# A change to a kernel

A Trainium2 kernel in raw Bass. Each change is traced through the code before it is run; then its result is given, and at the end why.

## The inputs

From the reference program:

~~~python
kernel_name = 'mk_decoder_preln_d1_seqx_r2_550fe2'
~~~

The reference program's inputs, by name, type and shape:

~~~text
x: float32 [16, 224, 512]
ctx_512: float32 [16, 750, 256]
L0_attn_Wq: float32 [512, 512]
L0_attn_Wk: float32 [512, 512]
L0_attn_Wo: float32 [512, 512]
L0_attn_U_b: float32 [512, 128]
L0_attn_V_b: float32 [512, 128]
L0_attn_W_b: float32 [512, 128]
L0_attn_bias_b: float32 [512]
L0_attn_U_t: float32 [512, 128]
L0_attn_V_t: float32 [512, 128]
L0_attn_W_t: float32 [512, 128]
L0_attn_X_t: float32 [512, 128]
L0_attn_bias_t: float32 [512]
L0_attn_alpha: float32 []
L0_xattn_Wq: float32 [512, 512]
L0_xattn_Wkv: float32 [1024, 256]
L0_xattn_Wo: float32 [512, 512]
L0_ffn_gate_w: float32 [32, 512]
L0_ffn_gate_b: float32 [32]
L0_ffn_w1: float32 [32, 513, 2048]
L0_ffn_w2: float32 [32, 2049, 512]
~~~

## The kernel

This version passes the check below. Parts that the changes do not touch are left out, as marked.

~~~python
from contextlib import ExitStack
import concourse.bass as bass
from concourse import mybir
F32 = mybir.dt.float32
F32R = mybir.dt.float32r
ALU = mybir.AluOpType
ACT = mybir.ActivationFunctionType
AX = mybir.AxisListType
P = 128
BANK = 512
TOPK = 8
EPS = 1e-5
# ... lines 13 to 44 left out
def build(nc, x, ctx_in, aWq, aWk, aWo, U_b, V_b, W_b, bias_b, U_t, V_t, W_t, X_t, bias_t, alpha,
          xWq, xWkv, xWo, gate_w, gate_b, w1, w2, out):
    B, T, D = x.shape
    _, S, DC = ctx_in.shape
    R = V_b.shape[1]
    E, _, H = w1.shape
# ... lines 51 to 53 left out
    KD, KC = D // P, DC // P
    TT = T // 2
    SK = 125
    NK = S // SK
    SC = (0, 376, S)
    G = KD
    LAST = B - 1
# ... lines 61 to 78 left out
    def before(job, kind, b):
# ... lines 80 to 85 left out
        if kind == "tail":
# ... lines 87 to 89 left out
    es = ExitStack()
    with es:
        def sem(name):
            return es.enter_context(nc.semaphore(name))
        def sb(stack, name, shape, dt=F32):
            return stack.enter_context(nc.sbuf_tensor(name, shape, dt))
# ... lines 96 to 104 stand in the diff
        HC = H // BANK
        HT = BANK // P
        chunk_in = [sem(f"chunk_in{i}") for i in range(SLOTS)]
        ones = sb(es, "ones", [P, T])
        small = sb(es, "small", [P, 3, 2])
        halves, minus, eps_tile = small[:, 0, :], small[:, 1, :], small[:, 2, :]
        relay = sb(es, "relay", [1, 8])
        bias_row = sb(es, "bias_row", [TT, D])
        wo_T = sb(es, "wo_T", [P, KD, D])
        gate_T = sb(es, "gate_T", [P, KD, E])
        gate_bias = sb(es, "gate_bias", [E, 1])
# ... lines 116 to 118 left out
        def inside(name, rows, shape, dt=F32):
            n = 4
            for d in shape:
                n *= d
            filled[0] += -(-n // 32) * 32
            return sb(home, name, [rows] + shape, dt)
        def end_slot():
            rest = -filled[0] % (8 * H) // 4
            if rest:
                inside(f"rest{filled[0] // (8 * H)}", P, [rest])
        in_q = inside("in_q", P, [KD, 2 * R])
# ... lines 130 to 150 stand in the diff
        q_lo = inside("q_lo", P, [T], F32R)
        end_slot()
        x_loaded = sem("x_loaded")
        ctx_loaded = sem("ctx_loaded")
        with ExitStack() as st:
            n_aq = sb(st, "n_aq", [P, KD, D])
            n_ak = sb(st, "n_ak", [P, KD, D])
            n_ao = sb(st, "n_ao", [P, KD, D])
            n_xq = sb(st, "n_xq", [P, KD, D])
            n_xo = sb(st, "n_xo", [P, KD, D])
# ... lines 161 to 164 left out
            ao_T = sb(st, "ao_T", [P, KD, D])
# ... lines 166 to 173 left out
            s_out = sem("s_out")
# ... lines 175 to 179 left out
            loads = [("xq", n_xq[:], rows(xWq)), ("ao", n_ao[:], rows(aWo)),
# ... lines 181 to 187 left out
                     ("bb", bcol[:, 0, :], bias_b.rearrange("(k p) -> p k", p=P)),
# ... lines 189 to 191 left out
            flips = []
            needs = {}
            for name, src, dst in (("xq", n_xq, wq_T), ("ao", n_ao, ao_T), ("xo", n_xo, wo_T)):
                needs[len(flips)] = name
# ... lines 196 to 206 stand in the diff
                def _(sp):
                    for name, dst, src in loads:
                        with nc.allow_non_contiguous_dma("bias columns"):
                            sp.dma_start(dst, src).then_inc(loaded[name], 16)
                    sp.dma_start(x_in[:], x[0, :, :].rearrange("(p t) d -> p t d", p=TT)
                                 ).then_inc(x_loaded, 16)
                    sp.dma_start(ctx_nat[:], ctx_in[0, :, :].rearrange("(k p) d -> p k d", p=SK)
# ... lines 214 to 217 left out
                def _(pool):
                    nc.gpsimd.memset(ident[:], 0.0).then_inc(s_iz, 1)
                    pool.wait_ge(s_iz, 1)
                    nc.gpsimd.affine_select(out=ident[:], in_=ident[:], compare_op=ALU.not_equal,
# ... lines 222 to 228 left out
                def _(pe):
                    pe.wait_ge(s_id, 1)
                    n = 0
                    for group in flips:
                        if n in needs:
# ... lines 234 to 245 stand in the diff
                                                   n_gate[:, kd * P:(kd + 1) * P],
                                                   ident[0:E, 0:E])
                    last.then_inc(s_full, 1)
                    n += 1
                    for names, w, v in ((("aq", "vb", "vt"), n_aq, vv), (("ak", "wb", "wt"), n_ak, ww)):
                        for name in names:
# ... lines 252 to 257 stand in the diff
                                                        start=(k == 0), stop=(k == KD - 1))
                            last.then_inc(s_full, 1)
                            n += 1
# ... lines 261 to 272 stand in the diff
                                                start=(k == 0), stop=(k == KD - 1))
# ... lines 274 to 279 stand in the diff
                                                   inv_count[:].rearrange("p (n t) -> p t n", t=2)[:, t, :],
                                                   ident[:])
# ... lines 282 to 284 left out
                def _(act):
                    n = 0
                    for group in flips:
                        act.wait_ge(s_full, n + 1)
                        nc.scalar.copy(group[0][1], bank[n % 8][:]).then_inc(s_out, 1)
                        n += 1
                    act.wait_ge(s_full, n + 1)
                    nc.scalar.copy(gate_T[:].rearrange("p k e -> p (k e)"),
                                   bank[n % 8][:, 0:KD * E]).then_inc(s_out, 1)
                    n += 1
                    for dst in (in_q, in_k):
                        for m in range(KD):
                            act.wait_ge(s_full, n + 1)
                            nc.scalar.copy(dst[:, m, :], bank[n % 8][:, 0:2 * R]).then_inc(s_out, 1)
                            n += 1
                    act.wait_ge(s_full, n + 1)
                    nc.scalar.copy(mix_out[:, 0, :], bank[n % 8][:]).then_inc(s_out, 1)
# ... lines 302 to 304 left out
                    nc.scalar.mul(mix_out[:, 1, :], bank[n % 8][:], al[:, 0:1]).then_inc(s_out, 1)
                    n += 1
                    act.wait_ge(s_full, n + 1)
                    nc.scalar.copy(bias_row[:], bank[n % 8][0:TT, :]).then_inc(s_out, 1)
                    n += 1
                    act.wait_ge(s_full, n + 1)
                    nc.scalar.copy(inv_col[:], bank[n % 8][0:TT, 0:2 * P].rearrange(
                        "p (t n) -> p t n", t=2)[:, :, 0]).then_inc(s_out, 1)
                @block.vector
                def _(dve):
                    nc.vector.memset(ones[:], 1.0).then_inc(s_one, 1)
                    dve.wait_ge(s_one, 1)
                    nc.vector.tensor_tensor_scan(inv_count[:], ones[:], ones[:], 0.0, ALU.mult,
# ... lines 318 to 323 stand in the diff
                                            ALU.mult).then_inc(s_bias, 1)
                    dve.wait_ge(s_bias, 1)
# ... lines 326 to 330 left out
        def load_chunk(sp, e, q, slot):
            n = 2 * H
            if q < 2:
                src = w1[bass.ds(e, 1), 0:D1, :].rearrange("o (p k) n -> p (o k n)", p=P)
# ... lines 335 to 343 left out
        for i in range(G):
# ... lines 345 to 348 left out
            if i == 3:
                max_hi = inside("max_hi", 8, [TT], F32R)
# ... lines 351 to 353 left out
        ring = sb(es, "ring", [P, SLOTS, 2 * H])
        lay = ExitStack()
        x1 = sb(lay, "x1", [TT, 2, D])
        x1_kept = sb(lay, "x1_kept", [TT, 2, D])
        x2 = sb(lay, "x2", [TT, 2, D])
        xh = sb(lay, "xh", [TT, 2, D])
        xr = x2
        stats = sb(lay, "stats", [TT, 3, 2, 6])
        mean_var = sb(lay, "mean_var", [TT, 3, 2, 2])
        rstd = sb(lay, "rstd", [TT, 3, 2])
        shift = sb(lay, "shift", [TT, 3, 2])
# ... lines 365 to 374 stand in the diff
        logits = sb(lay, "logits", [E, T])
# ... lines 376 to 393 stand in the diff
        k_ready = sem("k_ready")
        v_ready = sem("v_ready")
# ... lines 396 to 400 left out
        mt_ready = sem("mt_ready")
        k_stacked = [sem(f"k_stacked{i}") for i in range(G)]
        q_stacked = [sem(f"q_stacked{i}") for i in range(G)]
        max_stacked = [sem(f"max_stacked{i}") for i in range(G)]
# ... lines 405 to 411 left out
        pv_done = sem("pv_done")
# ... lines 413 to 432 left out
        constants = sem("constants")
# ... lines 434 to 451 left out
        def isint(b):
            return isinstance(b, int)
# ... lines 454 to 467 left out
        def chunk(c):
            return slice(SC[c], SC[c + 1])
# ... lines 470 to 476 left out
        with nc.Block() as block:
            @block.sync
            def _(sp):
                def value(x):
                    return x if isint(x) else sp.snap(x)
# ... lines 482 to 487 left out
                def load_ctx(b):
                    b = value(b)
                    sp.wait_ge(ctx_ready, b * 4)
                    sp.dma_start(ctx_nat[:], ctx_in[b, :, :].rearrange("(k p) d -> p k d", p=SK)
                                 if isint(b) else ctx_in[bass.ds(b, 1), :, :].rearrange(
                                     "o (k p) d -> p (o k) d", p=SK)).then_inc(ctx_loaded, 16)
                def stack(b, kt):
# ... lines 495 to 498 left out
                    for j in range(4):
                        src = slice(j * HD, (j + 1) * HD)
                        for r, part in enumerate((q_hi, q_hi, q_lo)):
# ... lines 502 to 504 left out
                    for j in range(4):
                        src = slice(j * HD, (j + 1) * HD)
                        for r, part in enumerate((k_hi, k_lo, k_hi)):
                            sp.dma_start(k_st[slot][r * HD:(r + 1) * HD, j, :].bitcast(F32),
                                         part[src, :].bitcast(F32)).then_inc(k_stacked[slot], 16)
                def store(b):
                    sp.wait_ge(x2_ready, b * 2 + 2)
                    dst = out[b, :, :].rearrange("(p t) d -> p t d", p=TT) if isint(b) else \
                        out[bass.ds(b, 1), :, :].rearrange("o (p t) d -> p (o t) d", p=TT)
                    sp.dma_start(dst, x2[:]).then_inc(x2_stored, 16)
                def keep_weight(b):
# ... lines 516 to 521 stand in the diff
                def expert_biases():
                    for c in range(HC):
                        sp.dma_start(b1_rows[c * E:(c + 1) * E, :],
                                     w1[:, D1, c * BANK:(c + 1) * BANK]).then_inc(b1_loaded, 16)
                def step(kind, b):
# ... lines 527 to 530 left out
                        return
                    if kind == "tail":
                        sp.wait_ge(scores_ready, (LAST * 4 + 3) * 12 + 1)
# ... lines 534 to 539 stand in the diff
                    if kind != "last":
                        load_x(b + 1)
                    for kt in range(4):
# ... lines 543 to 546 left out
                        elif kind != "last":
                            stack(b + 1, kt - 1)
                        if kt == 0 and kind != "last":
# ... lines 550 to 557 stand in the diff
                            sp.wait_ge(q_ready, 4 * B)
                            sp.wait_ge(k_ready, 8 * B)
                            first_weights([1, 2])
                            sp.wait_ge(q_stacked[3], 192 * B)
                            sp.wait_ge(k_stacked[3], 192 * B)
                            first_weights([3])
                        if kind == "last" and kt >= 2:
                            sp.wait_ge(scores_ready, (LAST * 4 + kt - 1) * 12)
                            first_weights([2 + kt])
                batches(sp, step)
                sp.wait_ge(x2_stored, 16 * B)
                sp.wait_ge(router_stored, 16 * B)
            @block.gpsimd
            def _(pool):
# ... lines 572 to 583 stand in the diff
                    nc.gpsimd.tensor_tensor(rstd[:, which, :], mean_var[:, which, :, 1],
                                            eps_tile[0:TT], ALU.add).then_inc(eps_done, 1)
                    nc.gpsimd.tensor_tensor(shift[:, which, :], mean_var[:, which, :, 0],
# ... lines 587 to 593 left out
                def bias(b):
                    pool.drain()
                    pool.wait_ge(xh_ready, b * 4 + 2)
                    nc.gpsimd.tensor_tensor(x_in[:], x_in[:],
                                            bias_row[:].unsqueeze(1).to_broadcast([TT, 2, D]),
# ... lines 599 to 607 left out
                def sum_keys(b, kt, c):
# ... lines 609 to 611 left out
                    lo, hi = p[:, :, 0:T], p[:, :, T:2 * T]
# ... lines 613 to 650 left out
            def _(act):
                def fill(job, kind, b):
                    bb = batch_of(job, kind, b)
                    ps = bank_of(job, kind)
                    s, per, i = OUT[job]
                    full = number(job, kind, b) + 1
                    if job[:2] in ("xt", "yt", "rt"):
                        dst = {"xt": xT, "yt": yT, "rt": rT}[job[:2]]
                        act.wait_ge(work_full, full)
                        nc.scalar.copy(dst[:, 2 * i:2 * i + 2, :].rearrange("p k n -> p (k n)"),
                                       ps[:, 0:2 * T]).then_inc(s, 1)
# ... lines 662 to 669 stand in the diff
                            act.wait_ge(q_stacked[slot], n * 192)
                        act.wait_ge(work_full, full)
                        nc.scalar.copy(q_hi[:], ps[:, 0:T]).then_inc(q_hi_ready, 1)
                    elif job[0] == "k":
                        kt, c = i // 2, i % 2
                        if c == 0 and not (isint(bb) and bb == 0 and kt == 0):
                            slot, n = group_before(bb, kt)
                            act.wait_ge(k_stacked[slot], n * 192)
                        act.wait_ge(work_full, full)
                        nc.scalar.copy(k_hi[:, chunk(c)], ps[:, 0:SC[c + 1] - SC[c]]
                                       ).then_inc(k_hi_ready, 1)
                    elif job[0] == "v":
                        act.wait_ge(work_full, full)
                        nc.scalar.copy(v[:, i, :], ps[0:SK, :]).then_inc(s, 1)
                    elif job == "gate":
                        act.wait_ge(work_full, full)
                        nc.scalar.activation(logits[:], ps[0:E, 0:T], ACT.Identity,
                                             bias=gate_bias[:, 0:1]).then_inc(s, 1)
                    elif job[:2] == "wt":
# ... lines 689 to 696 stand in the diff
                    act.wait_ge(rstd_done, n + 1)
                    for t in range(2):
                        nc.scalar.activation(dst[:, t, :], src[:, t, :], ACT.Identity,
                                             bias=shift[:, which, t:t + 1],
                                             scale=rstd[:, which, t:t + 1]).then_inc(s, 1)
                def mixer_apply(b, n):
                    if not (isint(b) and b == 0):
                        act.wait_ge(yt_ready, b * 2)
                    norm_apply(0, n, x_in, xh, xh_ready)
                def attention_apply(b, n):
                    act.wait_ge(xt_ready, b * 2 + 2)
                    norm_apply(1, n, x1, xh, xh_ready)
                def router_apply(b, n):
                    act.wait_ge(x2_stored, b * 16 + 16)
# ... lines 711 to 717 stand in the diff
                    nc.scalar.activation(expo[:], logits[:], ACT.Exp, bias=neg_top,
                                         accum_out=expo_sum).then_inc(expo_ready, 1)
# ... lines 720 to 723 left out
                def exp(b, kt, u):
                    c, j = u // 4, u % 4
                    n = 3 * kt + c
                    if not (isint(b) and b == 0 and n < 2):
                        act.wait_ge(pv_done, b * 12 + (n - 1))
                        act.wait_ge(keys_summed, b * 12 + (n - 1))
                    act.wait_ge(scores_ready, (b * 4 + kt) * 12 + (u + 1))
                    nc.scalar.activation(probs[n % 2][:, j, :], bank[5 + u % 2][0:SK, 0:2 * T],
# ... lines 732 to 778 left out
            def _(dve):
# ... lines 780 to 800 left out
                def fill(job, kind, b):
                    bb = batch_of(job, kind, b)
                    ps = bank_of(job, kind)
                    s, per, i = OUT[job]
                    full = number(job, kind, b) + 1
                    if job == "pz":
                        dve.wait_ge(work_full, full)
                        nc.vector.tensor_tensor_scan(z_mix[:], ones[:], ps[:, 0:T], 0.0,
                                                     ALU.mult, ALU.add).then_inc(s, 1)
                    elif job == "pc":
                        dve.wait_ge(work_full, full)
# ... lines 812 to 815 left out
                    elif job == "pa":
                        dve.wait_ge(work_full, full)
                        a0, a1 = ps[:, 0:T], ps[:, T:2 * T]
                        nc.vector.tensor_tensor(a1, a1, inv_count[:], ALU.mult).then_inc(mixed, 1)
                        dve.wait_ge(mixed, bb * 4 + 1)
                        nc.vector.tensor_tensor(g_mix[:, 0, :], a0, c_mix[:, 0, :], ALU.mult
                                                ).then_inc(mixed, 1)
                        dve.wait_ge(mixed, bb * 4 + 2)
                        dve.wait_ge(scanned, bb * 3 + 2)
                        nc.vector.tensor_tensor(a1, a1, c_mix[:, 1, :], ALU.mult
                                                ).then_inc(mixed, 1)
                        dve.wait_ge(mixed, bb * 4 + 4)
                        dve.wait_ge(scanned, bb * 3 + 1)
                        nc.vector.tensor_tensor(g_mix[:, 1, :], a1, z_mix[:], ALU.mult
                                                ).then_inc(s, 1)
                    elif job[:3] == "mix":
                        if i == 0:
                            dve.wait_ge(x_bias_ready, bb + 1)
                            if not (isint(bb) and bb == 0):
                                dve.wait_ge(x1_kept_ready, bb)
                        dve.wait_ge(work_full, full)
# ... lines 837 to 840 left out
                    elif job[0] == "q":
                        dve.wait_ge(work_full, full)
                        dve.wait_ge(q_hi_ready, bb * 4 + (i + 1))
                        nc.vector.tensor_tensor(q_lo[:], ps[:, 0:T], q_hi[:].bitcast(F32),
                                                ALU.subtract).then_inc(s, 1)
                    elif job[0] == "k":
                        c = i % 2
                        dve.wait_ge(work_full, full)
                        dve.wait_ge(k_hi_ready, bb * 8 + (i + 1))
                        nc.vector.tensor_tensor(k_lo[:, chunk(c)], ps[:, 0:SC[c + 1] - SC[c]],
                                                k_hi[:, chunk(c)].bitcast(F32), ALU.subtract
                                                ).then_inc(s, 1)
                    elif job[:3] == "out":
                        if i == 0:
                            dve.wait_ge(x1_kept_ready, bb + 1)
                            if not (isint(bb) and bb == 0):
                                dve.wait_ge(x2_stored, bb * 16)
                        dve.wait_ge(work_full, full)
                        nc.vector.tensor_tensor(x2[:, i, :], ps[0:TT, :], x1_kept[:, i, :],
# ... lines 860 to 869 stand in the diff
                    nc.vector.max(top8[:], logits[:]).then_inc(top8_ready, 1)
                    dve.wait_ge(top8_ready, b + 1)
                    nc.vector.tensor_scalar(neg_top, top8[:, 0:1], -1.0, None, ALU.mult
                                            ).then_inc(neg_ready, 1)
                    nc.vector.match_replace(beaten[:], top8[:], logits[:], NEG
                                            ).then_inc(router_chain, 1)
                def router_weight(b):
# ... lines 877 to 879 left out
                    nc.vector.scalar_tensor_tensor(out=weight[0:E, :], in0=beaten[:], scalar=NEG,
# ... lines 881 to 907 left out
                def normalise(b, kt):
                    g = b * 4 + kt
                    dve.wait_ge(den_done, g + 1)
                    nc.vector.transpose(o_T[:, kt, :], bank[7][:, T:2 * T]).then_inc(inv_ready, 1)
# ... lines 912 to 980 left out
            def _(pe):
                def fill(job, kind, b):
                    bb = batch_of(job, kind, b)
                    ps = bank_of(job, kind)
# ... lines 985 to 988 left out
                    if job[:2] in ("xt", "yt", "rt"):
                        src = xr if job[0] == "r" else xh
                        if job[:2] == "xt":
                            pe.wait_ge(xh_ready, bb * 4 + 2)
                        elif job[:2] == "yt":
                            pe.wait_ge(xh_ready, bb * 4 + 4)
                        else:
                            pe.wait_ge(xr_ready, bb * 2 + 2)
                        for kk in range(2):
                            for t in range(2):
                                kd = 2 * i + kk
# ... lines 1000 to 1002 left out
                    elif job[:2] == "ct":
                        kc, half = i % 2, i // 2
                        pe.wait_ge(ctx_loaded, bb * 16 + 16)
# ... lines 1006 to 1009 left out
                    elif job in ("pa", "pc", "pz"):
                        w = {"pa": in_q, "pc": in_k, "pz": in_z}[job]
                        pe.wait_ge(xt_ready, bb * 2 + 2)
                        for g in range(1 if job == "pz" else 2):
                            for kd in range(KD):
                                last = nc.tensor.matmul(ps[:, g * T:(g + 1) * T],
                                                        w[:, kd, g * R:(g + 1) * R], xT[:, kd, :],
                                                        start=(kd == 0), stop=(kd == KD - 1))
                    elif job[:3] == "mix":
                        pe.wait_ge(scanned, bb * 3 + 3)
                        for g in range(2):
                            last = nc.tensor.matmul(ps[0:TT, :], tokens(g_mix[:, g, :], i),
                                                    mix_out[:, g, :], start=(g == 0), stop=(g == 1))
                    elif job[0] == "q":
                        pe.wait_ge(yt_ready, bb * 2 + 2)
                        for kd in range(KD):
                            last = nc.tensor.matmul(ps[:, 0:T], wq_T[:, kd, i * P:(i + 1) * P],
                                                    yT[:, kd, :], start=(kd == 0),
                                                    stop=(kd == KD - 1))
# ... lines 1029 to 1045 stand in the diff
                            last = nc.tensor.matmul(ps[0:TT, :], tokens(o_T[:, kt, :], i),
                                                    wo_T[:, kt, :], start=(kt == 0),
                                                    stop=(kt == G - 1))
                    elif job == "gate":
                        pe.wait_ge(rt_ready, bb * 2 + 2)
                        for kd in range(KD):
                            last = nc.tensor.matmul(ps[0:E, 0:T], gate_T[:, kd, :], rT[:, kd, :],
                                                    start=(kd == 0), stop=(kd == KD - 1))
                    elif job[:2] == "wt":
                        pe.wait_ge(weight_ready, bb + 1)
                        last = nc.tensor.transpose(ps[0:TT, 0:P], tokens(weight[:], i),
                                                   ident[:])
                    elif job == "merge":
                        pe.wait_ge(wt_ready, bb * 2 + 2)
                        for t in range(2):
                            last = nc.tensor.matmul(ps[0:E, :], weight_T[:, t, :], xr[:, t, :],
                                                    start=(t == 0), stop=(t == 1))
# ... lines 1063 to 1072 stand in the diff
                    slot = kt
                    if n == 0:
                        pe.wait_ge(q_stacked[slot], b * 192 + 192)
                        pe.wait_ge(k_stacked[slot], b * 192 + 192)
                        if not (isint(b) and b == 0 and kt == 0):
                            pe.wait_ge(max_ready, b * 4 + kt)
                    elif n >= 3:
                        pe.wait_ge(s_drained, (b * 4 + kt) * 16 + (n - 2))
                    nc.tensor.matmul(bank[2 + n % 3][0:TT, 0:SC[c + 1] - SC[c]],
                                     q_st[slot][0:3 * HD, j, t * TT:(t + 1) * TT],
                                     k_st[slot][0:3 * HD, j, chunk(c)],
                                     start=True, stop=True).then_inc(s_full1, 1)
                def turn_max(b, kt):
                    pe.wait_ge(q_max_ready, b * 4 + (kt + 1))
                    nc.tensor.transpose(bank[2][0:8, 0:TT], q_max[:], ident[0:TT, 0:TT]
                                        ).then_inc(s_full1, 1)
                def scores_T(b, kt, u):
                    c, j = u // 4, u % 4
                    slot = kt
# ... lines 1092 to 1098 stand in the diff
                        k = 2 * c + kk
                        last = nc.tensor.matmul(bank[5 + u % 2][0:SK, kk * T:(kk + 1) * T],
                                                k_st[slot][:, j, k * SK:(k + 1) * SK],
                                                q_st[slot][:, j, :], start=True, stop=True)
                    last.then_inc(scores_ready, 1)
                def values(b, kt, c):
                    p = probs[(3 * kt + c) % 2]
                    if c == 0:
                        if not (isint(b) and b == 0 and kt == 0):
                            pe.wait_ge(o_ready, b * 4 + kt)
                    if kt == 0:
                        pe.wait_ge(v_ready, b * NK + 2 * (c + 1))
# ... lines 1111 to 1119 left out
                    last.then_inc(pv_done, 1)
# ... lines 1121 to 1189 left out
        tok_ready = sem("tok_ready")
# ... lines 1191 to 1218 left out
        with nc.Block() as block:
# ... lines 1220 to 1285 left out
            def _(act):
                def hidden(i, e2, first):
# ... lines 1288 to 1291 left out
                    nc.scalar.copy(hid[:, e2, :], bank[e2][:]).then_inc(h_out, 1)
# ... lines 1293 to 1295 left out
                    nc.scalar.activation(hid_T[:, e2].rearrange("p t m -> p (t m)"),
                                         bank[2 + e2][:], ACT.Gelu).then_inc(ht_ready, 1)
# ... lines 1298 to 1300 left out
                    nc.scalar.copy(o_sb[:, e2, :], bank[5 + e2][:]).then_inc(o_copied, 1)
# ... lines 1302 to 1312 left out
            def _(dve):
                for c in range(HC):
                    part = slice(c * 32, (c + 1) * 32)
                    nc.vector.tensor_copy(adder[part, :], ident[part, part]
                                          ).then_inc(adder_ready, 1)
                dve.wait_ge(b1_flipped, 1)
# ... lines 1319 to 1331 stand in the diff
                    if first and e2 == 0:
                        dve.wait_ge(b1_ready, 1)
                    for t in range(HT):
                        ps = bank[2 + e2][:, t * P:(t + 1) * P].rearrange("p (c m) -> p c m", c=HC)
                        last = nc.vector.tensor_tensor(
                            ps, ps, b1_T[:, t, :, bass.ds(e, 1)].to_broadcast([P, HC, 32]),
# ... lines 1338 to 1367 left out
            def _(pe):
# ... lines 1369 to 1382 left out
                def expert(i, e2, first):
                    e = i * 2 + e2
                    pe.wait_ge(tok_ready, e + 1)
# ... lines 1386 to 1458 left out
def kernel(**inputs):
# ... lines 1460 to 1464 left out
    for name in _INS:
# ... lines 1466 to 1469 left out
        args.append(nc.dram_tensor(f"in_{name}", a.shape, mybir.dt.from_np(a.dtype),
                                   kind="ExternalInput").ap())
    args.append(nc.dram_tensor("out_0", inputs["x"].shape, F32, kind="ExternalOutput").ap())
# ... lines 1473 to 1475 left out
~~~

## The check

Each version is built for the chip and then run in the instruction-level simulator with its race detector on. The run must end, and the outputs must be finite and agree with the reference within bounds. A version can fail by a data race, a semaphore race, a deadlock, NaN or inf, wrong values, a read of memory that it has not written, or a refusal by the build. The simulator fills memory that was never written with NaN and refuses most reads of bytes that still belong to an earlier tile.

## Change 1, to the kernel above

~~~diff
--- before.py
+++ after.py
@@ -96,9 +96,12 @@
         bank = [es.enter_context(nc.psum_tensor(f"bank{i}", [P, BANK], F32)) for i in range(8)]
         router = nc.dram_tensor("router", [B, E, T], F32).ap()
         o_rows = nc.dram_tensor("o_rows", [B, E, D], F32).ap()
+        routed = nc.dram_tensor("routed", [B, P, KD * E], F32).ap()
         ident = sb(es, "ident", [P, P])
-        merged_T = sb(es, "merged_T", [P, KD, E, B])
-        b1_rows = sb(es, "b1_rows", [P, BANK])
+        late = sb(es, "late", [P, NK * D])
+        wv_lo = sb(es, "wv_lo", [P, KC, D], F32R)
+        merged_T = late[:, 0:B * KD * E].rearrange("p (b k e) -> p b k e", b=B, k=KD)
+        b1_rows = late[:, B * KD * E:B * KD * E + BANK]
         b1_loaded = sem("b1_loaded")
         SLOTS = 8
         D1, H1 = KD * P, H
@@ -130,21 +133,20 @@
         in_k = inside("in_k", P, [KD, 2 * R])
         in_z = inside("in_z", P, [KD, R])
         mix_out = inside("mix_out", P, [2, D])
-        a_mix = inside("a_mix", P, [2, T])
         inv_col = inside("inv_col", TT, [2])
+        inv_count = inside("inv_count", P, [T])
         end_slot()
-        inv_count = inside("inv_count", P, [T])
         wq_T = inside("wq_T", P, [KD, D])
-        wk_T = inside("wk_T", P, [KC, D])
-        c_mix = inside("c_mix", P, [2, T])
+        wk_hi = inside("wk_hi", P, [KC, D], F32R)
+        wk_lo = inside("wk_lo", P, [KC, D], F32R)
         end_slot()
         x_in = inside("x_in", TT, [2, D])
         ctx_nat = inside("ctx_nat", SK, [NK, DC])
-        ctx_T = inside("ctx_T", P, [KC, S])
+        ctx_hi = inside("ctx_hi", P, [KC, S], F32R)
         end_slot()
-        wv_T = inside("wv_T", P, [KC, D])
+        wv_hi = inside("wv_hi", P, [KC, D], F32R)
         yT = inside("yT", P, [KD, T])
-        z_mix = inside("z_mix", P, [T])
+        c_mix, g_mix = yT[:, 0:2, :], yT[:, 2:4, :]
         k_hi = inside("k_hi", P, [S], F32R)
         k_lo = inside("k_lo", P, [S], F32R)
         q_hi = inside("q_hi", P, [T], F32R)
@@ -196,11 +198,18 @@
                 for i in range(KD):
                     flips.append([(src[:, o, i * P:(i + 1) * P], dst[:, i, :]) for o in range(KD)])
             needs[len(flips)] = "kv"
-            for h, dst in ((0, wk_T), (1, wv_T)):
+            KV0 = len(flips)
+            kv_lo = []
+            for h, dst, lo in ((0, wk_hi, wk_lo), (1, wv_hi, wv_lo)):
                 for i in range(KC):
                     flips.append([(n_kv[:, h * KD + o, i * P:(i + 1) * P], dst[:, i, :])
                                   for o in range(KD)])
+                    kv_lo.append((dst[:, i, :], lo[:, i, :]))
             NF = len(flips)
+            s_lo = sem("s_lo")
+            def lo_taken(pe, n):
+                if KV0 <= n - 8 < KV0 + len(kv_lo):
+                    pe.wait_ge(s_lo, n - 8 - KV0 + 1)
             N_SETUP = NF + 1 + 2 * KD + 2 + 1 + 1
             with nc.Block() as block:
                 @block.sync
@@ -234,12 +243,14 @@
                             pe.wait_ge(loaded[needs[n]], 16)
                         if n >= 8:
                             pe.wait_ge(s_out, n - 7)
+                            lo_taken(pe, n)
                         for o, (src, _) in enumerate(group):
                             last = nc.tensor.transpose(bank[n % 8][:, o * P:(o + 1) * P], src,
                                                        ident[:])
                         last.then_inc(s_full, 1)
                         n += 1
                     pe.wait_ge(s_out, n - 7)
+                    lo_taken(pe, n)
                     pe.wait_ge(loaded["gate"], 16)
                     for kd in range(KD):
                         last = nc.tensor.transpose(bank[n % 8][:, kd * E:(kd + 1) * E],
@@ -252,6 +263,7 @@
                             pe.wait_ge(loaded[name], 16)
                         for m in range(KD):
                             pe.wait_ge(s_out, n - 7)
+                            lo_taken(pe, n)
                             for k in range(KD):
                                 last = nc.tensor.matmul(bank[n % 8][:, 0:2 * R],
                                                         w[:, k, m * P:(m + 1) * P], v[:, k, :],
@@ -261,12 +273,14 @@
                     for g in range(2):
                         pe.wait_ge(loaded["ub" if g == 0 else "ut"], 16)
                         pe.wait_ge(s_out, n - 7)
+                        lo_taken(pe, n)
                         for k in range(KD):
                             last = nc.tensor.matmul(bank[n % 8][:], uu[:, g, k, :], ao_T[:, k, :],
                                                     start=(k == 0), stop=(k == KD - 1))
                         last.then_inc(s_full, 1)
                         n += 1
                     pe.wait_ge(s_out, n - 7)
+                    lo_taken(pe, n)
                     pe.wait_ge(s_bias, 3)
                     for k in range(KD):
                         last = nc.tensor.matmul(bank[n % 8][0:TT, :], bwide[:, k, :], ao_T[:, k, :],
@@ -274,6 +288,7 @@
                     last.then_inc(s_full, 1)
                     n += 1
                     pe.wait_ge(s_out, n - 7)
+                    lo_taken(pe, n)
                     pe.wait_ge(s_cnt, 2)
                     for t in range(2):
                         last = nc.tensor.transpose(bank[n % 8][0:TT, t * P:(t + 1) * P],
@@ -318,6 +333,11 @@
                                                  ALU.add).then_inc(s_cnt, 1)
                     dve.wait_ge(s_cnt, 1)
                     nc.vector.reciprocal(inv_count[:], inv_count[:]).then_inc(s_cnt, 1)
+                    for i, (hi, lo) in enumerate(kv_lo):
+                        n = KV0 + i
+                        dve.wait_ge(s_out, n + 1)
+                        nc.vector.tensor_tensor(lo, bank[n % 8][:], hi.bitcast(F32), ALU.subtract
+                                                ).then_inc(s_lo, 1)
                     for name in ("bb", "bt", "al"):
                         dve.wait_ge(loaded[name], 16)
                     nc.vector.tensor_scalar(bmix[:], bcol[:, 1, :], al[:, 0:1], None,
@@ -365,10 +385,9 @@
         inv_q = sb(lay, "inv_q", [P, T // 32])
         xT = sb(lay, "xT", [P, KD, T])
         rT = xT
-        g_mix = a_mix
         maxes = sb(lay, "maxes", [TT, 4, 2, 2])
         q_max = sb(lay, "q_max", [TT, 8])
-        v = sb(lay, "v", [SK, NK, D])
+        v = late[0:SK, :].rearrange("p (k d) -> p k d", k=NK)
         probs = [sb(lay, f"probs{i}", [SK, 4, 2 * T]) for i in range(2)]
         psum_keys = sb(lay, "psum_keys", [SK, 4, T])
         o_T = sb(lay, "o_T", [P, G, T])
@@ -376,18 +395,24 @@
         top8 = sb(lay, "top8", [E, 8])
         row_sums = sb(lay, "row_sums", [E, 3])
         neg_top, expo_sum, inv_sum = (row_sums[:, i:i + 1] for i in range(3))
-        beaten = sb(lay, "beaten", [E, T])
+        z_mix = sb(lay, "z_mix", [P, T])
+        beaten = z_mix[0:E, :]
         weight = sb(lay, "weight", [P, T])
         expo = weight[0:E, :]
         weight_T = sb(lay, "weight_T", [TT, 2, E])
-        merged = sb(lay, "merged", [P, D])
+        merged = xh[:, 0, :]
+        m_now = sb(lay, "m_now", [P, KD, E])
+        ctx_lo = sb(lay, "ctx_lo", [P, KC, S], F32R)
         work_full = sem("work_full")
         xt_ready = sem("xt_ready")
         mixed = sem("mixed")
         scanned = sem("scanned")
         x1_ready = sem("x1_ready")
         yt_ready = sem("yt_ready")
+        ctx_hi_ready = sem("ctx_hi_ready")
         ctx_ready = sem("ctx_ready")
+        m_stored = sem("m_stored")
+        routed_loaded = sem("routed_loaded")
         q_hi_ready = sem("q_hi_ready")
         q_ready = sem("q_ready")
         k_hi_ready = sem("k_hi_ready")
@@ -516,6 +541,19 @@
                     sp.wait_ge(weight_ready, b + 1)
                     sp.dma_start(router[bass.ds(b, 1), :, :].rearrange("o e t -> e (o t)"),
                                  weight[0:E, :]).then_inc(router_stored, 16)
+                def keep_routed(b):
+                    b = value(b)
+                    sp.wait_ge(mt_ready, b + 1)
+                    sp.dma_start(routed[b] if isint(b) else routed[bass.ds(b, 1)].rearrange(
+                        "o p n -> p (o n)"), m_now[:].rearrange("p k e -> p (k e)")
+                                 ).then_inc(m_stored, 16)
+                def recall_routed():
+                    sp.wait_ge(pv_done, 12 * B)
+                    expert_biases()
+                    sp.wait_ge(m_stored, 16 * B)
+                    sp.dma_start(merged_T[:, 0:LAST].rearrange("p b k e -> p b (k e)"),
+                                 routed[0:LAST].rearrange("b p n -> p b n")
+                                 ).then_inc(routed_loaded, 16)
                 def first_weights(slots):
                     for slot in slots:
                         load_chunk(sp, slot // 4, slot % 4, slot)
@@ -534,6 +572,7 @@
                         first_weights([6])
                         sp.wait_ge(scores_ready, (LAST * 4 + 4) * 12)
                         first_weights([7])
+                        recall_routed()
                         store(b - 1)
                         keep_weight(b - 1)
                         return
@@ -550,8 +589,9 @@
                             load_ctx(b + 1)
                         if kt == 3 and kind != "first":
                             keep_weight(b - 1)
+                        if kt == 3 and kind != "first":
+                            keep_routed(b - 1)
                         if kind == "last" and kt == 1:
-                            expert_biases()
                             sp.wait_ge(x1_ready, 2 * B)
                             first_weights([0])
                             sp.wait_ge(v_ready, NK * B)
@@ -572,12 +612,13 @@
                 def fill_constants():
                     pool.drain()
                     nc.gpsimd.memset(weight[:], 0.0).then_inc(constants, 1)
-                    nc.gpsimd.memset(merged[:], 0.0).then_inc(constants, 1)
-                    pool.wait_ge(constants, 2)
+                    nc.gpsimd.memset(m_now[:], 0.0).then_inc(m_stored, 16)
+                    pool.wait_ge(constants, 1)
+                    pool.wait_ge(m_stored, 16)
                     for i in range(G):
                         nc.gpsimd.memset(k_st[i][3 * HD:3 * HD + 2, :, :].bitcast(F32), 1.0
                                          ).then_inc(constants, 1)
-                    pool.wait_ge(constants, 6)
+                    pool.wait_ge(constants, 1 + G)
                 def root(which, n):
                     pool.drain()
                     pool.wait_ge(agg_done, n * 2 + 2)
@@ -662,8 +703,8 @@
                     elif job[:2] == "ct":
                         kc, half = i % 2, i // 2
                         act.wait_ge(work_full, full)
-                        nc.scalar.copy(ctx_T[:, kc, half * 3 * SK:(half + 1) * 3 * SK],
-                                       ps[:, 0:3 * SK]).then_inc(s, 1)
+                        nc.scalar.copy(ctx_hi[:, kc, half * 3 * SK:(half + 1) * 3 * SK],
+                                       ps[:, 0:3 * SK]).then_inc(ctx_hi_ready, 1)
                     elif job[0] == "q":
                         if not (isint(bb) and bb == 0 and i == 0):
                             slot, n = group_before(bb, i)
@@ -689,8 +730,6 @@
                         act.wait_ge(work_full, full)
                         nc.scalar.copy(weight_T[:, i, :], ps[0:TT, 0:E]).then_inc(s, 1)
                     elif job == "merge":
-                        if isint(bb) or kind == "mid":
-                            act.wait_ge(constants, 4)
                         act.wait_ge(work_full, full)
                         nc.scalar.copy(merged[0:E, :], ps[0:E, :]).then_inc(s, 1)
                 def norm_apply(which, n, src, dst, s):
@@ -711,7 +750,7 @@
                     norm_apply(2, n, x2, xr, xr_ready)
                 def router_exp(b):
                     if isint(b) and b == 0:
-                        act.wait_ge(constants, 4)
+                        act.wait_ge(constants, 1)
                     else:
                         act.wait_ge(router_stored, b * 16)
                     act.wait_ge(neg_ready, b + 1)
@@ -860,10 +899,20 @@
                                                 ALU.add).then_inc(s, 1)
                     elif job == "mt":
                         dve.wait_ge(work_full, full)
-                        nc.vector.tensor_copy(
-                            merged_T[:, :, :, bass.ds(bb, 1)],
-                            ps[:].rearrange("p (k e o) -> p k e o", k=KD, o=1)[:, :, 0:E, :]
-                        ).then_inc(s, 1)
+                        if kind == "tail":
+                            dst = merged_T[:, LAST]
+                        else:
+                            dve.wait_ge(m_stored, bb * 16 + 16)
+                            dst = m_now[:]
+                        nc.vector.tensor_copy(dst, ps[:, 0:KD * TT].rearrange(
+                            "p (k n) -> p k n", k=KD)[:, :, 0:E]).then_inc(s, 1)
+                    elif job[:2] == "ct":
+                        kc, cols = i % 2, slice(i // 2 * 3 * SK, (i // 2 + 1) * 3 * SK)
+                        dve.wait_ge(work_full, full)
+                        dve.wait_ge(ctx_hi_ready, bb * 4 + (i + 1))
+                        nc.vector.tensor_tensor(ctx_lo[:, kc, cols], ps[:, 0:3 * SK],
+                                                ctx_hi[:, kc, cols].bitcast(F32), ALU.subtract
+                                                ).then_inc(s, 1)
                 def router_top(b):
                     dve.wait_ge(logits_ready, b + 1)
                     relay_wait(b, 6)
@@ -1029,17 +1078,23 @@
                     elif job[0] == "k":
                         kt, c = i // 2, i % 2
                         pe.wait_ge(ctx_ready, bb * 4 + 4)
+                        terms = [(wk_hi, ctx_hi), (wk_hi, ctx_lo), (wk_lo, ctx_hi)]
                         for kc in range(KC):
-                            last = nc.tensor.matmul(ps[:, 0:SC[c + 1] - SC[c]],
-                                                    wk_T[:, kc, kt * P:(kt + 1) * P],
-                                                    ctx_T[:, kc, chunk(c)], start=(kc == 0),
-                                                    stop=(kc == KC - 1))
+                            for n, (w, z) in enumerate(terms):
+                                last = nc.tensor.matmul(ps[:, 0:SC[c + 1] - SC[c]],
+                                                        w[:, kc, kt * P:(kt + 1) * P],
+                                                        z[:, kc, chunk(c)],
+                                                        start=(kc == 0 and n == 0),
+                                                        stop=(kc == KC - 1 and n == 2))
                     elif job[0] == "v":
                         pe.wait_ge(ctx_ready, bb * 4 + 4)
+                        terms = [(ctx_hi, wv_hi), (ctx_hi, wv_lo), (ctx_lo, wv_hi)]
                         for kc in range(KC):
-                            last = nc.tensor.matmul(ps[0:SK, :], ctx_T[:, kc, i * SK:(i + 1) * SK],
-                                                    wv_T[:, kc, :], start=(kc == 0),
-                                                    stop=(kc == KC - 1))
+                            for n, (z, w) in enumerate(terms):
+                                last = nc.tensor.matmul(ps[0:SK, :],
+                                                        z[:, kc, i * SK:(i + 1) * SK], w[:, kc, :],
+                                                        start=(kc == 0 and n == 0),
+                                                        stop=(kc == KC - 1 and n == 2))
                     elif job[:3] == "out":
                         pe.wait_ge(o_ready, bb * 4 + 4)
                         for kt in range(G):
@@ -1063,10 +1118,10 @@
                     elif job == "mt":
                         pe.wait_ge(merged_ready, bb + 1)
                         for kd in range(KD):
-                            last = nc.tensor.transpose(ps[:, kd * P:(kd + 1) * P],
-                                                       merged[:].rearrange(
+                            last = nc.tensor.transpose(ps[:, kd * TT:(kd + 1) * TT],
+                                                       merged.rearrange(
                                                            "e (p k) -> e k p", k=KD)[:, kd, :],
-                                                       ident[:])
+                                                       ident[0:TT, 0:TT])
                     last.then_inc(work_full, 1)
                 def scores(b, kt, n):
                     j, t, c = n // 4, n // 2 % 2, n % 2
@@ -1092,7 +1147,7 @@
                     if u == 0:
                         pe.wait_ge(max_stacked[slot], b * 32 + 32)
                         if isint(b) and b == 0:
-                            pe.wait_ge(constants, 6)
+                            pe.wait_ge(constants, 1 + G)
                     if not (isint(b) and b == 0 and kt == 0 and u < 2):
                         pe.wait_ge(probs_ready, (b * 4 + kt) * 12 + (u - 1))
                     for kk in range(2):
@@ -1319,13 +1374,14 @@
                 nc.vector.tensor_copy(b1_T[:].rearrange("p t c e -> p (t c e)"), bank[4][:]
                                       ).then_inc(b1_ready, 1)
                 dve.wait_ge(cleared, 1)
+                dve.wait_ge(routed_loaded, 16)
                 def take(i, e2, first):
                     e = i * 2 + e2
                     if not first:
                         dve.wait_ge(h_full, e - 1)
                     nc.vector.tensor_copy(tok[:, e2, :, 0:B],
-                                          merged_T[:, :, bass.ds(e, 1), :].rearrange(
-                                              "p k o b -> p (k o) b")).then_inc(tok_ready, 1)
+                                          merged_T[:, :, :, bass.ds(e, 1)].rearrange(
+                                              "p b k o -> p (k o) b")).then_inc(tok_ready, 1)
                 def add_biases(i, e2, first):
                     e = i * 2 + e2
                     dve.wait_ge(ht_full, e + 1)
~~~

### Trace

1. Hunks in order.
 - `late` [P, NK*D] and `wv_lo` are new. `merged_T` and `b1_rows` become views of `late`, and a DRAM tensor `routed` appears.
 - Home slots: `a_mix` goes, `inv_count` moves to slot 0, `wk_T` becomes `wk_hi`/`wk_lo`, `ctx_T` becomes `ctx_hi`, `wv_T` becomes `wv_hi`. `c_mix, g_mix` become views of `yT`.
 - Setup: `kv_lo`, `s_lo`, `lo_taken`, and a DVE subtraction loop.
 - Main layout: `v` is a view of `late`, `beaten` of `z_mix`, `merged` of `xh[:, 0, :]`; `m_now` and `ctx_lo` are new, as are `ctx_hi_ready`, `m_stored` and `routed_loaded`.
 - SP: `keep_routed`, `recall_routed`, and `expert_biases` moved to the tail. Pool: `constants` counts change.
 - ACT and DVE `ct` fills split into hi and lo. `mt` goes to `m_now` or `merged_T[:, LAST]`. PE k and v use three terms, and `mt` uses TT columns. Expert block: `routed_loaded` wait and new `take` indexing.

2. Sizes. `half * 3 * SK` and the 750-column context give NK=6; `i % 2` gives KC=2; D=512, KD=4; 32-row parts with HC=4 give E=32. One slot is 8*H=16384 B. The old slot 3 fits only with T below 256; T=224, TT=112 suits the `T // 32` use. `late` is 3072 floats, and B*128+512 fits in it for B up to 20.

3. Slots. Slot 0: 4096+4096+2048+4096+32+896 = 15264. Slot 1: 8192+4096+4096 = 16384 exactly, so `rest` is 0. Slot 2: 4096+6144+6016 = 16256. Slot 3: 4096+3584+6016+1792 = 15488. None spills, so the overlay with `ring` keeps its alignment.

4. Space in the main phase, from printed lines. es: 512+12288+4096+896+64+2048+8192+512+32 = 28640. Ring: 131072. lay: four 4096 tiles, xT 3584, probs 14336, psum_keys and o_T 7168, logits, z_mix and weight 2688, ctx_lo 6016, m_now 512, weight_T 256, small ones about 480, so about 51424. The total is about 211136 against the about 208 KiB that the Trainium skill's SBUF page leaves after the descriptor scratch. About 1,700 bytes remain.

5. Setup banks. Flips: 12 for xq, ao and xo, then 4 for kv, so KV0=12 and NF=16. DVE reads bank n%8 after `dve.wait_ge(s_out, n + 1)`, so ACT's copy of the same bank is finished. PE reuses these banks at n=20..23. At n=20, `lo_taken` waits `s_lo` 1; at n=23 it waits 4. The gate is n=16, aq 17..20 and ak 21..24, all with the call. Is there a cycle? DVE needs `s_out` 13..16, which ACT reaches without `s_lo`. None.

6. Operands. `wk_hi` is F32R written by ACT; `lo` is F32R written by DVE from PSUM minus SBUF, one PSUM input. The k matmul pairs F32R with F32R, moving widths 376 and 374. The v matmul uses a 125-column stationary slice, the shape the scores already use in F32R. `start` holds only at kc=0, n=0 and `stop` only at kc=1, n=2: one group of six.

7. `ct`. ACT copies and increments `ctx_hi_ready`; DVE waits `bb * 4 + (i + 1)`, subtracts, and increments `s`. PE k and v wait `ctx_ready` bb*4+4, which now implies both halves. Could ACT's next `ctx_hi` write overtake a read? Its `work_full` follows earlier PE jobs, and the Trainium skill's PSUM page says matmuls complete in program order. The DVE dispatch over jobs is in lines left out; q and k already appear in both `fill` functions.

8. `m_stored`. The Pool memset adds 16. For bb=0 DVE waits 16, copies, then `keep_routed(0)` waits `mt_ready` 1 and brings it to 32. For bb=1 DVE waits 32. Calls cover b-1 = 0..B-2, so the final value is 16+16*(B-1) = 16*B, exactly the recall's wait. The DMA page advises a semaphore that is 0 at its first DMA use; here it is 16. The increments are serialised by DVE and SP waits, so no wait can be met by a different mixture, but the advice is broken and stays a risk.

9. `late`. `recall_routed` waits `pv_done` 12*B, so every read of `v` is over before `b1_rows` and `merged_T[:, 0:LAST]` are written. The tail's DVE write to `merged_T[:, LAST]` follows a PE job that depends on the last attention output, hence on all value matmuls. The three column ranges are disjoint. `take` reads after `routed_loaded` 16; the DRAM read follows `m_stored` 16*B. The tail SP wait on `pv_done` needs no later SP store.

10. `mt`. The input is [112,128] with `ident[0:TT, 0:TT]` and the output [128,112] at kd*112, ending at column 448. DVE reads 0:E of each. Rows 32..111 of `merged` hold old `xh` values, which are finite and land in unread columns. `take` reads "p b k o -> p (k o) b", matching the b, k, e layout.

11. Is `xh` free when `merge` writes it? The merge's `work_full` follows the earlier transposes in PE order. Is `mt` done before the next `mixer_apply` overwrites it? That function's `yt_ready` wait does not name `mt`, but it also waits on `rstd_done`, reached through DVE statistics. If the `mt` fill precedes those on DVE, this closes. SP's `keep_routed(b - 1)` sits at kt 3 and the next x load is used a step later, which fits. The job order itself is left out.

12. `c_mix`/`g_mix` in `yT`. Within one batch, pc and pa write, mix reads after `scanned`, and only then does the yt copy arrive. Across batches, pc of b+1 must follow q(b,3). The DVE write waits its own `work_full`, so PE order settles it if q(b,3) is issued first. The order list is left out; SP stacks group 3 early in the step, which suits it.

13. `z_mix`/`beaten`. Both are written by DVE; pz and pa finish before x1, while the router's top-8 belongs later in the step. Its exact place is also left out.

14. Ring reuse. Slot 0 is loaded after `x1_ready` 2*B, past `inv_count`. Slots 1 and 2 wait `q_ready`, `k_ready` and `v_ready`, past `wk_lo` and `ctx_hi`. Slot 3 waits the stacks, past `yT`.

15. `constants`. The weight memset gives 1 and the four `k_st` memsets give 5 = 1+G; the printed waits at 1 and 1+G match. `expo` needs only the first.

16. Weighing. No printed line yields a failure. The riskiest new access is the reuse of `xh` as `merged`, closed by the merge's `work_full` on one side and by the DVE-to-`rstd_done` chain on the other, the latter resting on unseen order. A data race there or in `yT` would be the likeliest failure. The forecast is a pass.

Verdict before the run: it passes the check (chance of passing: 66 in 100).

### Result

The version passed the check. It also gave the right result on a Trainium2 chip.

## Why change 1 passed

A near version failed with a data race:

~~~text
RaceCondition: Serialization hazard (Pool instruction with Q7 core 6 writing SBUF partitions 96-111 then Pool instruction with Q7 core 0 writing SBUF partitions 96-111): the earlier instruction is Pool instruction #23 and engine Pool is only synchronized with Pool instructions through #22 when the current instruction issues; two Q7 cores both reading, or both writing, the same 16 SBUF partitions at the same time can corrupt data and hang the Pool engine (seen on trn2 hardware). Make the Pool engine wait for the earlier instruction's completion before it issues the current one.
Earlier instruction:
[cut]
~~~

From that version to this one:

~~~diff
--- before.py
+++ after.py
@@ -615,4 +615,5 @@
                     nc.gpsimd.memset(m_now[:], 0.0).then_inc(m_stored, 16)
                     pool.wait_ge(constants, 1)
+                    pool.wait_ge(m_stored, 16)
                     for i in range(G):
                         nc.gpsimd.memset(k_st[i][3 * HD:3 * HD + 2, :, :].bitcast(F32), 1.0
~~~

The easiest place to break is `fill_constants` on Pool. `memset(m_now[:], 0.0)` starts at partition 0 and spans 128 partitions, so core 6 writes partitions 96-111. The memsets of `k_st[i][3 * HD:3 * HD + 2]` start at partition 96 (HD is 32), so there core 0 writes in 96-111. The tiles differ; the partitions are the same.

The message states the deciding rule: two Q7 cores must not both write the same 16 partitions at once. The GPSIMD page says consecutive Pool instructions are no barrier between cores. Once the memset of `m_now` increments `m_stored`, `wait_ge(constants, 1)` covers only the memset of `weight`. The added `pool.wait_ge(m_stored, 16)` covers the second one.

The near version lacks that line. Its message has core 6 against core 0 on 96-111, with Pool synchronised through #22 and the earlier instruction #23. These are likely the memsets of `weight` (#22) and `m_now` (#23), then the first `k_st` memset. In the kernel before the change, the memset of `merged` incremented `constants`, and `pool.wait_ge(constants, 2)` covered both.

The trace in hindsight. The forecast was right, but no step examined what decides the near case. Step 15 counts `constants` as 1 and 1+G, correctly, and never asks what orders the memset of `m_now` before the `k_st` memsets. Step 8 uses that memset's 16 only for the later DMA counts.

Step 8's doubt, an initial 16 on `m_stored` before its first DMA, goes against the DMA page's "must be 0 at first DMA use". The checker accepted it, and the chip run gave the right result. Steps 7, 11, 12 and 13 rested partly on left-out job order. The pass reports no race in `xh` or `yT` and no lack of space.

To carry over. When a Pool memset's increment moves to another semaphore, check that a Pool wait or an explicit drain still covers the memset before Pool's next instruction with a different start partition writes the same partitions, even in another tile.
